# A change to a kernel

A Trainium2 kernel in Tile. Each change is traced through the code before it is run; then its result is given, and at the end why.

## The inputs

The reference program's inputs, by name, type and shape:

~~~text
x: float32 [32, 128, 128]
ctx_1024: float32 [32, 128, 128]
L0_attn_qn_w: float32 [128]
L0_attn_qn_b: float32 [128]
L0_attn_q_w: float32 [128, 128]
L0_attn_q_b: float32 [128]
L0_attn_kvn_w: float32 [128]
L0_attn_kvn_b: float32 [128]
L0_attn_kv_w: float32 [128, 256]
L0_attn_kv_b: float32 [256]
L0_attn_out_w: float32 [128, 128]
L0_attn_out_b: float32 [128]
L0_attn_ln_w: float32 [8]
L0_attn_ln_b: float32 [8]
L0_attn_rh_w: float32 [128, 1]
L0_attn_rh_b: float32 [1]
L0_xattn_w_kv: float32 [128, 2048]
L0_xattn_w_q: float32 [128, 1024]
L0_xattn_w_out1: float32 [1024, 128]
L0_xattn_w_out2: float32 [128, 128]
L0_xattn_gamma: float32 [128]
L0_ffn_router_weight: float32 [16, 128]
L0_ffn_e_bias: float32 [16]
L0_ffn_gate_w: float32 [16, 64, 128]
L0_ffn_up_w: float32 [16, 64, 128]
L0_ffn_down_w: float32 [16, 128, 64]
L0_ffn_sh_gate_w: float32 [128, 128]
L0_ffn_sh_up_w: float32 [128, 128]
L0_ffn_sh_down_w: float32 [128, 128]
L1_attn_w_qkv: float32 [384, 128]
L1_attn_w_out: float32 [128, 128]
L1_attn_sorf_signs: float32 [16, 4, 3, 64]
L1_attn_sorf_scales: float32 [16, 4, 64]
L1_xattn_w_q: float32 [128, 128]
L1_xattn_b_q: float32 [128]
L1_xattn_w_k: float32 [128, 128]
L1_xattn_b_k: float32 [128]
L1_xattn_w_v: float32 [128, 128]
L1_xattn_b_v: float32 [128]
L1_xattn_w_o: float32 [128, 128]
L1_xattn_b_o: float32 [128]
L1_ffn_gate_w: float32 [16, 128]
L1_ffn_expert_bias: float32 [16]
L1_ffn_w1: float32 [16, 128, 128]
L1_ffn_w2: float32 [16, 128, 128]
L1_ffn_w3: float32 [16, 128, 128]
L1_ffn_sw1: float32 [128, 128]
L1_ffn_sw2: float32 [128, 128]
L1_ffn_sw3: float32 [128, 128]
~~~

## The kernel

This version passes the check below. Parts that the changes do not touch are left out, as marked.

~~~python
from contextlib import ExitStack, contextmanager
import numpy as np
import concourse.bass as bass
import concourse.tile as tile
from concourse import mybir
from concourse._compat import with_exitstack
F32 = mybir.dt.float32
I32 = mybir.dt.int32
AF = mybir.ActivationFunctionType
ALU = mybir.AluOpType
AX = mybir.AxisListType
B, S, D = 32, 128, 128
T = B * S
GB = 4
GT = GB * S
NG = T // GT
NH, HD = 16, 8
XC, XD = 8, 64
E = 16
BIG = 1e30
def _constants():
# ... lines 22 to 47 left out
    pair, part = (p % HD) // 2, p % 2
# ... lines 49 to 57 left out
def _swap(w):
    return w.reshape(*w.shape[:-1], -1, 2)[..., ::-1].reshape(w.shape)
def _layout(i):
    col = lambda v: np.asarray(v).reshape(128, 1)
    rows = lambda v, n: np.broadcast_to(np.asarray(v).reshape(1, -1), (128, n))
    chunks = lambda w: w.reshape(-1, 128, w.shape[-1]).transpose(1, 0, 2).reshape(128, -1)
    i = {k: np.asarray(v) for k, v in i.items()}
    kvw, kvb = i["L0_attn_kv_w"], i["L0_attn_kv_b"]
    xkv = i["L0_xattn_w_kv"]
# ... lines 67 to 72 stand in the diff
            "qn_w": col(i["L0_attn_qn_w"]),
            "qn_b": col(i["L0_attn_qn_b"]),
            "kvn_w": col(i["L0_attn_kvn_w"]),
# ... lines 76 to 107 left out
            "tiles": rows(128 * np.arange(8, dtype=np.float32), 8),
# ... lines 109 to 130 left out
        "w0f": {
            "r": i["L0_ffn_router_weight"].T,
            "g": i["L0_ffn_gate_w"].reshape(1024, 128).T,
            "u": i["L0_ffn_up_w"].reshape(1024, 128).T,
            "d": chunks(i["L0_ffn_down_w"].transpose(0, 2, 1).reshape(1024, 128)),
# ... lines 136 to 141 stand in the diff
        "w1f": {
            "r": i["L1_ffn_gate_w"].T,
            "gud": np.stack(
# ... lines 145 to 156 left out
def _spans(pieces):
    out, at = {}, 0
# ... lines 159 to 163 left out
    def __init__(self, tile_, spans):
        self.tile, self.spans = tile_, spans
# ... lines 166 to 172 left out
def general_decoder(ctx: ExitStack, tc: tile.TileContext, ins, spans, out: bass.AP):
    nc = tc.nc
    res = ctx.enter_context(tc.tile_pool(name="res", bufs=1))
    st = ctx.enter_context(tc.tile_pool(name="st", bufs=4))
    psum = ctx.enter_context(tc.tile_pool(name="psum", bufs=1, space=bass.MemoryType.PSUM))
    def sm(shape, name):
        return psum.tile(shape, F32, name=name, tag="sm", bufs=3)
    def sc(shape, name):
        return psum.tile(shape, F32, name=name, tag="sc", bufs=5)
    mm = nc.tensor.matmul
    def load(name, eng, tag=None):
        n = ins[name].shape[1]
        t = res.tile([128, n], F32, name="in_" + name, tag=tag or name)
        eng.dma_start(out=t, in_=ins[name])
        return _Pieces(t, spans[name])
    x = [res.tile([128, GT], F32, name=f"x{g}") for g in range(NG)]
    cx = [res.tile([128, GT], F32, name=f"ctx{g}") for g in range(NG)]
# ... lines 190 to 192 left out
    K = load("const", nc.sync)
# ... lines 194 to 196 left out
    W0X = load("w0x", nc.sync, "wide")
    load_groups(cx, ins["ctx"], nc.sync)
    W0F = load("w0f", nc.sync)
    W1A = load("w1a", nc.sync)
    W1X = load("w1x", nc.sync)
    ident = K["ident"]
    ones = res.tile([128, 128], F32, name="ones")
# ... lines 204 to 209 left out
        tiles = [res.tile(shape, F32, name=f"{name}{k}") for k in range(n)]
        for t in tiles:
            fill(t)
        turn = [0]
# ... lines 214 to 229 left out
        for _ in range(3):
# ... lines 231 to 240 left out
        mm(pc, lhsT=K["center"], rhs=src, start=True, stop=True)
# ... lines 242 to 255 left out
        _, ve = variance(sq, GB, 1e-5)
# ... lines 257 to 262 left out
    def rep(ap, n, at):
        ap = ap.unsqueeze(at)
        shape = list(ap.shape)
        shape[at] = n
        return ap.to_broadcast(shape)
    def values8(src, w, b):
        pv = sm([128, NH, HD], "pval")
        mm(pv, lhsT=src[:, bass.ts(b, S)], rhs=w, start=True, stop=True)
# ... lines 271 to 275 left out
        mm(po, lhsT=w, rhs=aT, start=True, stop=True)
# ... lines 277 to 289 left out
    def grouped(head, per=GB):
        made = {}
        def get(u):
            for h in (u // per, (u + 1) // per):
                if h not in made and h < NG * GB // per:
                    made[h] = head(h)
            return made[u // per]
        return get
    def attention8(wk, head, w_v, bv, scale, finish):
        made, aTs = grouped(head), {}
# ... lines 300 to 347 left out
        wk = phase("l0a")
# ... lines 349 to 450 left out
        wk = phase("l0x")
# ... lines 452 to 485 left out
        made, aTs = grouped(head, HB), {}
        halves = [slice(64 * r, 64 * r + 64) for r in range(2)]
# ... lines 488 to 589 left out
    NBR = 8
    def pick(v, n, k, desc):
        m = v.shape[1]
        eq = st.tile([128, m, n], F32, name=f"eq{n}", bufs=2)
        top = st.tile([128, m], F32, name=f"top{n}", bufs=2)
        for _ in range(k):
            nc.vector.tensor_reduce(top, v, AX.X, ALU.max)
            nc.vector.tensor_tensor(eq, v, rep(top, n, 2), ALU.is_equal)
            nc.vector.tensor_tensor(eq, eq, rep(desc, m, 1), ALU.mult)
            nc.vector.tensor_reduce(top, eq, AX.X, ALU.max)
            nc.vector.tensor_tensor(eq, eq, rep(top, n, 2), ALU.is_equal)
            nc.vector.scalar_tensor_tensor(v, eq, -BIG, v, ALU.mult, ALU.add)
    def picked(v):
        nc.vector.tensor_scalar(v, v, -0.1 * BIG, None, ALU.is_lt)
# ... lines 604 to 609 left out
        pairs = wk.tile([128, NBR * 4, 6], F32, name="pairs", bufs=2)
        for d, at in ((1, 0), (2, 3), (3, 5)):
            w = 4 - d
            nc.vector.tensor_tensor(pairs[:, :, at : at + w], v4[:, :, 0:w], v4[:, :, d:4], ALU.add)
        gs = wk.tile([128, NBR, 4], F32, name="gs", bufs=2)
# ... lines 615 to 621 left out
        den = st.tile([128, NBR], F32, name="den")
# ... lines 623 to 637 left out
        top = st.tile([128, NBR], F32, name="rtop")
# ... lines 639 to 641 left out
        den = st.tile([128, NBR], F32, name="den")
# ... lines 643 to 648 left out
        wk = phase(tag)
        nch = E // per
# ... lines 651 to 653 left out
        hs = [wk.tile([128, GT], F32, name=f"hx{g}", bufs=1) for g in range(NG)]
# ... lines 655 to 689 left out
                sg = wk.tile([128, GT], F32, name="sg", bufs=3)
# ... lines 691 to 708 left out
        wk = phase("l1a")
# ... lines 710 to 714 left out
        mm(p1, lhsT=had, rhs=w1, start=True, stop=True)
# ... lines 716 to 718 left out
        mm(p2, lhsT=had[:, 0:NF], rhs=w2, start=True, stop=True)
# ... lines 720 to 786 left out
        wk = phase("l1x")
# ... lines 788 to 807 left out
    def phase(name):
        return phases[-1].enter_context(tc.tile_pool(name=name, bufs=2, reuse_waits="tile"))
# ... lines 810 to 824 left out
def fast_decoder(ctx: ExitStack, tc: tile.TileContext, ins, spans, out: bass.AP):
    nc = tc.nc
    res = ctx.enter_context(tc.tile_pool(name="res", bufs=1))
    st = ctx.enter_context(tc.tile_pool(name="st", bufs=4))
    edge = ctx.enter_context(tc.tile_pool(name="edge", bufs=1, reuse_waits="tile"))
# ... lines 830 to 834 left out
    sm, sc, sums, quad = (of_psum(tag) for tag in ("sm", "sc", "sums", "quad"))
    last = [None]
    def mm(*args, **kw):
        last[0] = nc.tensor.matmul(*args, **kw)
# ... lines 839 to 845 left out
    def load(name, eng, pool=None):
        n = ins[name].shape[1]
        t = (pool or res).tile([128, n], F32, name="in_" + name, bufs=1)
        eng.dma_start(out=t, in_=ins[name])
        return _Pieces(t, spans[name])
    x = [res.tile([128, GB, D], F32, name=f"x{g}") for g in range(NG)]
    cx = [res.tile([128, GT], F32, name=f"ctx{g}") for g in range(NG)]
# ... lines 853 to 857 left out
    K = load("few", nc.sync)
    F = load("fast", nc.sync, res0)
    ident = K["ident"]
    WIDE = ins["w0x"].shape[1] + ins["w0f"].shape[1]
    def load_wide(eng, *names):
        t = res.tile([128, WIDE], F32, name="wide")
        at, out = 0, []
# ... lines 865 to 872 left out
    (W0X, load_w0x), (W0F, load_w0f), _ = load_wide(nc.sync, "w0x", "w0f")
# ... lines 874 to 894 left out
    halves = {}
    for e in (-0.5, 0.5):
        halves[e] = res.tile([128, 1], F32, name=f"half{len(halves)}")
# ... lines 898 to 907 left out
        tiles = [pool.tile(shape, F32, name=f"{name}{k}", bufs=1) for k in range(n)]
        for t in tiles:
            fill(t)
        turn = [0]
# ... lines 912 to 930 left out
        for _ in range(3):
# ... lines 932 to 948 left out
        parts = st.tile([128, n, 6], F32, name=f"parts{n}")
# ... lines 950 to 955 left out
    def normed(wk, g, mv, r, n=None, second=nc.gpsimd):
        if n is None:
            n = wk.tile([128, GB, D], F32, name="xn", bufs=2)
# ... lines 959 to 965 left out
        pt = sm([128, GB, S], "pxn")
        for b in range(GB):
            nc.tensor.transpose(pt[:, b, :], n[:, b, :], ident)
        pt = pt.rearrange("p b s -> p (b s)")
# ... lines 970 to 987 left out
    def rep(ap, n, at):
        ap = ap.unsqueeze(at)
        shape = list(ap.shape)
        shape[at] = n
        return ap.to_broadcast(shape)
# ... lines 993 to 1008 left out
    def pieces(stage, k):
        made = stage(k)
        if made is not None:
            yield from made
    def steps(*stages, between=(), as_written=None, others=()):
# ... lines 1014 to 1023 left out
        def one(s):
# ... lines 1025 to 1040 left out
            for several in now:
                several = list(several)
# ... lines 1043 to 1056 left out
        for s in range(end if as_written is None else as_written):
            one(s)
        if as_written is not None:
            engines = {getattr(mybir.EngineType, name) for name in ("PE", "DVE", "Activation", "Pool", *others)}
            with tc.manual_schedule(engines=engines):
# ... lines 1062 to 1067 stand in the diff
        AT_BUFS = 2 if checked else 1
        spread = with_ones(wk, 3)
        def weights(u):
            g, b = divmod(u, GB)
            tok = bass.ts(b, S)
            v, qb, k = made[g]
# ... lines 1074 to 1080 left out
            for n in range(2):
                e.append(wk.tile([128, 8, S], F32, name="e", bufs=E_BUFS))
# ... lines 1083 to 1113 left out
        mm(p, lhsT=bv.to_broadcast([128, 128]), rhs=w, start=True, stop=True)
# ... lines 1115 to 1121 left out
        NQ = 3 * D + 1
        spare = wk.tile([128, 8, S], F32, name="e", bufs=E_BUFS).rearrange("p h s -> p (h s)")
        spare = spare[:, 0 : D + 2 * NQ]
# ... lines 1125 to 1127 left out
        raw = fused["w"]
# ... lines 1129 to 1133 left out
        mm(pw, lhsT=fused["center"], rhs=wf, start=True, stop=False)
# ... lines 1135 to 1138 left out
        share = wk.tile([128, 1], F32, name="share", bufs=1)
# ... lines 1140 to 1148 left out
        mm(pm, lhsT=halves[0.5].to_broadcast([128, 128]), rhs=most, start=True, stop=True)
# ... lines 1150 to 1152 left out
        factors, xn, hs, backs, ys, sqs, made = {}, {}, {}, {}, {}, {}, {}
# ... lines 1154 to 1241 left out
        stages = norms, scaled, biased, turn_in, project, head_means, head_squares, head_norms, turn
        return *stages, *attention8(wk, scale, made, F["o0"], False)
    def l0_xattn(wk):
        scale = float(XD**-0.5)
        HB = 2
        HT = HB * S
        halves = [slice(64 * r, 64 * r + 64) for r in range(2)]
        dram = ctx.enter_context(tc.tile_pool(name="l0xd", bufs=3, space=bass.MemoryType.DRAM))
        factors, xn, hs, made, es, vs, avs, recs, shares, o1s, outs = ({} for _ in range(11))
# ... lines 1251 to 1257 left out
        def project(name, w, some=range(0, XC, 2), early=False):
# ... lines 1259 to 1383 left out
    def first_layers(after):
        wk = phase("l0", attention_psum)
        norms, scaled, biased, turn_in, project, head_means, head_squares, head_norms, turn, *stages = l0_attn(wk, load_others)
        weights, average, finish = stages
# ... lines 1388 to 1391 left out
        first = lambda stage: lambda g: stage(wk, g)
# ... lines 1393 to 1401 left out
        steps(
# ... lines 1403 to 1431 left out
            between=[
# ... lines 1433 to 1445 left out
                (lambda _: choose(0, 5), 30, 1, 11),
                (filled, 17, 1, NT // 4),
            ],
# ... lines 1449 to 1473 stand in the diff
        pl = sm([128, 2 * S], "logits")
        for c, rows in enumerate(quarters):
            mm(pl[rows], lhsT=r, rhs=sources[c // 2][:, bass.ts(c % 2, 2 * S)], start=True, stop=True)
        t = wk.tile([128, GT], F32, name=name, bufs=2)[:, 0 : 2 * S]
        nc.scalar.copy(t, pl)
        pt = sm([128, 2, S], "plogits")
# ... lines 1480 to 1486 stand in the diff
        v = wk.tile([128, NBR, E], F32, name="v", bufs=1)
        nc.vector.tensor_tensor(v, s, rep(P["e_bias"], NBR, 1), ALU.add)
        yield
        v4 = v.rearrange("p b (q e) -> p (b q) e", e=4)
        pairs = wk.tile([128, NBR * 4, 6], F32, name="pairs", bufs=1)
        for d, at in ((1, 0), (2, 3), (3, 5)):
            w = 4 - d
            nc.vector.tensor_tensor(pairs[:, :, at : at + w], v4[:, :, 0:w], v4[:, :, d:4], ALU.add)
            yield
# ... lines 1496 to 1508 stand in the diff
        den = st.tile([128, NBR], F32, name="den")
        nc.vector.tensor_reduce(den, v, AX.X, ALU.add)
        yield
        nc.vector.tensor_scalar(den, den, 1e-20, None, ALU.add)
        yield
        nc.vector.reciprocal(den, den)
# ... lines 1515 to 1519 left out
    def greatest(v):
        t = st.tile([128, NBR, E], F32, name=f"eq{E}", bufs=2)
        best, same = t[:, :, 0:8], t[:, :, 8:12]
        for b in range(NBR):
            nc.vector.max(best[:, b], v[:, b])
            if b % 2:
                yield
        nc.vector.tensor_tensor(same, best[:, :, 0:4], best[:, :, 1:5], ALU.is_equal)
        some = off[:, 0 : 4 * NBR].rearrange("p (b k) -> p b k", k=4)
        nc.vector.tensor_tensor(some, some, same, ALU.add)
        yield
        return best
    def route_softmax(lg, wk):
# ... lines 1533 to 1538 left out
        best = yield from greatest(v)
# ... lines 1540 to 1545 left out
        top = st.tile([128, NBR], F32, name="rtop")
# ... lines 1547 to 1552 left out
        den = st.tile([128, NBR], F32, name="den")
        nc.vector.tensor_reduce(den, v, AX.X, ALU.add)
        yield
        nc.vector.reciprocal(den, den)
        yield
        comb = wk.tile([128, NBR, E], F32, name="comb", bufs=1)
# ... lines 1559 to 1565 stand in the diff
        groups = lambda n: range(n * NBR // GB, (n + 1) * NBR // GB)
        xn, hs, combs, choices, weights, shares = {}, {}, {}, {}, {}, {}
        def norm(wk, g):
            xn[g] = yield from norm_factors(g)
# ... lines 1570 to 1576 stand in the diff
            lg = logits(wk, W.wider("r", 32), [hs[g] for g in groups(n)], "xn")
            choices[n] = route(lg, n)
# ... lines 1579 to 1588 stand in the diff
            if n not in combs:
                choose(n)
            comb = combs.pop(n)
            pt = sm([128, S], "pct")
            nc.tensor.transpose(pt, comb.rearrange("p b e -> p (b e)"), ident)
            cT = wk.tile([128, GT], F32, name="xn", bufs=2)[:, 0:S]
            nc.scalar.copy(cT, pt)
            for i, g in enumerate(groups(n)):
                weights[g] = dram.tile([E, GT], F32, name="combined")
                dst = bass.AP(weights[g].tensor, weights[g].offset, [[S, GB], [GT, E], [1, S]])
                nc.sync.dma_start(out=dst, in_=cT[bass.ts(i, GB * E), :])
        def fetch(wk, g):
            cd = weights.pop(g)
            shares[g] = []
            for c in range(0, nch, NS):
                t = wk.tile([128, NS, GT], F32, name="share", bufs=16 // NS)
                shares[g].append(t)
                rows = 128 // per
# ... lines 1607 to 1702 stand in the diff
            self.pool_of_owners = wk
        def two_wide(self):
            return (t.rearrange("p (k b e) -> p k b e", k=4, e=E) for t in self.wide())
# ... lines 1706 to 1716 stand in the diff
            yield
            v = edge.tile([128, NBR, E], F32, name="v", bufs=1)
            nc.vector.tensor_tensor(v, s, rep(P["expert_bias"], NBR, 1), ALU.add)
            yield
            best = yield from greatest(v)
            ones, t = self.two_wide()
            self.ones[n] = ones, t
# ... lines 1724 to 1726 left out
            mask = self.masks[n] = by_rows.tile([128, NBR + 1, E], F32, name="mask", bufs=1)
# ... lines 1728 to 1730 left out
            raw = self.parts[n] = by_rows.tile([128, 4, NBR], F32, name="parts", bufs=len(SETS))
# ... lines 1732 to 1736 left out
            top = st.tile([128, NBR], F32, name="rtop")
# ... lines 1738 to 1742 left out
            den = st.tile([128, NBR], F32, name="den")
            nc.vector.tensor_reduce(den, by_batch, AX.X, ALU.add)
            nc.vector.reciprocal(den, den)
            yield
            nc.vector.tensor_tensor(raw, raw, rep(den, 4, 1), ALU.mult)
        def placed(self, n):
            mask, (ones, picked) = self.masks.pop(n), self.ones.pop(n)
            pp = sm([128, NBR + 1, E], "places")
# ... lines 1751 to 1757 stand in the diff
            tiles = by_rows.tile([128, E], F32, name="expert_tiles", bufs=1)
            small = self.square()
            t = small[:, :, 0:8]
            nc.vector.tensor_tensor(t, rep(pos[:, NBR], 8, 2), rep(self.C["tiles"], E, 1), ALU.is_gt)
            yield
            nc.vector.tensor_reduce(tiles, t, AX.X, ALU.add)
            yield
            ends = by_rows.tile([128, E], F32, name="expert_ends", bufs=1)
            t = small
            nc.vector.tensor_tensor(t, rep(K["desc16"], E, 1), rep(K["desc16"], E, 2), ALU.is_ge)
# ... lines 1768 to 1782 left out
            slots = by_rows.tile([128, 4, NBR], F32, name="slots", bufs=1)
# ... lines 1784 to 1797 left out
            of = self.of[n] = by_rows.tile([128, 1], F32, name="of", bufs=1)
            nc.vector.tensor_reduce(of, ends, AX.X, ALU.add)
            nc.vector.tensor_scalar(of, of, E - 1.0, None, ALU.min)
        def owned(self, n):
            pt = sm([1, S], "powner")
            nc.tensor.transpose(pt, self.of.pop(n), ident)
            self.owners[n] = self.pool_of_owners.tile([1, S], I32, name=f"owner{n}", bufs=1)
            nc.vector.tensor_copy(self.owners[n], pt)
        def way_out(self, n, some):
# ... lines 1807 to 1819 stand in the diff
        wk = phase(tag, mixture_psum)
        tables.later(wk)
        made = stages[-1]
        hs, choices, shares, NS = made["hs"], made["choices"], {}, made["NS"]
        xn, places, parts, owners = tables.xn, tables.places, tables.parts, tables.owners
        factors, held, ys, sgs, outs = ({} for _ in range(5))
        of_set = lambda n: range(n * NBR // GB, (n + 1) * NBR // GB)
        def norm(g):
            factors[g] = yield from norm_factors_by_vector(g)
        def scaled(g):
            xn[g] = wk.tile([128, GB, D], F32, name="xr", bufs=2)
            yield from normed(wk, g, *factors.pop(g), xn[g], nc.vector)
        def turn(g):
            hs[g] = wk.tile([128, GT], F32, name="hx", bufs=2)
# ... lines 1834 to 1836 left out
            t = wk.tile([128, NS, GT], F32, name="share", bufs=E // NS)
# ... lines 1838 to 1840 left out
        def routing(n):
            lg = logits(wk, W.wider("r", 32), [hs[g] for g in of_set(n)], "turned")
            choices[n] = tables.route(lg, n)
            next(choices[n])
        def chosen(n):
            yield from choices.pop(n)
# ... lines 1847 to 1855 left out
            xq = wk.tile([128, 4, D], F32, name="rows", bufs=3)
# ... lines 1857 to 1861 left out
                w = wk.tile([128, 3, S], F32, name="row_weights", bufs=12)
# ... lines 1863 to 1869 left out
        def rows_turned(n, q):
            xq, ws = held[n, q]
            pt = sm([128, 4, S], "prows")
            for j in range(4):
                nc.tensor.transpose(pt[:, j], xq[:, j], ident)
            h = wk.tile([128, 4, S], F32, name="hrows", bufs=2)
            nc.scalar.copy(h, pt)
            e = owner(n, 4 * q + 3, mybir.EngineType.Activation)
            here = W["gud"].rearrange("p (e f) -> p e f", e=E)[:, bass.ds(e, 1), :]
            nc.scalar.copy(ws[3].rearrange("p k f -> p (k f)"), here.rearrange("p e f -> p (e f)"))
            held[n, q] = h, ws
        def rows_up(n, q):
            h, ws = held[n, q]
            pg, pu = sc([128, 4, S], "pg"), sc([128, 4, S], "pu")
            for i, p in enumerate((pg, pu)):
                for j, w in enumerate(ws):
                    mm(p[:, j], lhsT=w[:, i], rhs=h[:, j], start=True, stop=True)
            sg = wk.tile([128, 4, S], F32, name="sgrows", bufs=2)
            nc.scalar.activation(sg, pg, AF.Silu)
            nc.vector.tensor_tensor(sg, sg, pu, ALU.mult)
            held[n, q] = sg, ws
        def rows_down(n, q):
            sg, ws = held.pop((n, q))
            py = sm([128, 4, D], "pyrows")
            for j, w in enumerate(ws):
                mm(py[:, j], lhsT=sg[:, j], rhs=w[:, 2], start=True, stop=True)
            y = wk.tile([128, 4, D], F32, name="yrows", bufs=2)
            nc.scalar.copy(y, py)
            nc.scalar.dma_start(out=four_tiles(rows_out[n], q), in_=y)
        def way_back(n, u):
            outs[n, u] = wk.tile([128, 4, D], F32, name="back", bufs=3)
            for k in range(4):
                nc.gpsimd.indirect_dma_start(
                    out=outs[n, u][:, k],
                    out_offset=None,
                    in_=rows_out[n],
                    in_offset=bass.IndirectOffsetOnAxis(ap=places[n][:, k, u : u + 1], axis=0),
                )
        def added(n, u):
            xb = x[n * NBR // GB + u // GB][:, u % GB, :]
            t = outs.pop((n, u))
            for k in range(4):
                nc.vector.scalar_tensor_tensor(xb, t[:, k], parts[n][:, k, u : u + 1], xb, ALU.mult, ALU.add)
# ... lines 1913 to 1919 left out
            sg = sgs[g, c] = wk.tile([128, GT], F32, name="sg", bufs=4)
# ... lines 1921 to 1936 left out
        dense = [(g, c) for g in range(NG) if g * GB // NBR not in SETS for c in range(E + 1)]
        alone = [(g, E) for g in range(NG) if g * GB // NBR in SETS]
# ... lines 1939 to 1945 left out
        END = NQ + Q + 1
# ... lines 1947 to 1955 left out
        waiting = []
        def ups(s):
            for item in at.get(s, ()):
                chunk_up(*item)
                waiting.append(item)
                yield
                if len(at[s]) > 1 and len(waiting) > 2:
                    chunk_down(*waiting.pop(0))
                    yield
        def downs(s):
            while len(waiting) > (2 if s < Q or END <= s < LAST - 3 else 0):
                chunk_down(*waiting.pop(0))
                yield
        def each(stage, keys):
            return lambda k: stage(*keys[k])
        def several(stage, keys):
            def run(_):
                for k in keys:
                    yield from pieces(stage, k)
            return run
# ... lines 1976 to 2240 left out
    mixture_psum = {"sm": 2, "sc": 4, "sums": 2}
    attention_psum = {"sm": 4, "quad": 1}
    E_BUFS = 6
    def phase(name, banks=plain_psum):
        kinds.clear()
        kinds.update(banks)
        space = bass.MemoryType.PSUM
        psums.append(
            phases[-1].enter_context(tc.tile_pool(name=name + "p", bufs=1, space=space, reuse_waits="tile"))
        )
        return phases[-1].enter_context(tc.tile_pool(name=name, bufs=2, reuse_waits="tile"))
    @contextmanager
    def scope():
        with ExitStack() as stack:
# ... lines 2255 to 2272 stand in the diff
        with scope():
# ... lines 2274 to 2291 stand in the diff
        last_layer("l1f", W1F, mixture1, of_expert, tables)
    bad = nc.values_load(
        flag[0:1, 0:1], min_val=0, max_val=1, skip_runtime_bounds_check_because="a comparison made it"
    )
    return bad
def tile_decoder(tc: tile.TileContext, ins, spans, out: bass.AP):
    bad = fast_decoder(tc, ins, spans, out)
    with tc.If(bad > 0):
        general_decoder(tc, ins, spans, out)
def kernel(**inputs):
    import concourse.bacc as _bacc
    from concourse.bass_utils import run_bass_kernel_spmd as _run
    pieces = {"const": _constants(), **_layout(inputs)}
# ... lines 2305 to 2320 left out
~~~

## The check

Each version is built for the chip and then run in the instruction-level simulator with its race detector on. The run must end, and the outputs must be finite and agree with the reference within bounds. A version can fail by a data race, a semaphore race, a deadlock, NaN or inf, wrong values, a read of memory that it has not written, or a refusal by the build. The simulator fills memory that was never written with NaN and refuses most reads of bytes that still belong to an earlier tile. Tile gives a tile its slot at its first write; tiles of one tag take their slots in the order in which the code first writes them, while other ready work may be reordered; a deadlock over slots is found when the kernel is built. The race detector takes semaphore waits and drains, with what follows from them, as order. Queue order serves between TensorE's matmuls and transposes, except in the row-tile case below; on another engine it does not order a compute instruction's write after an earlier compute instruction's read, whatever the distance. It also counts as data races, when nothing orders them, two engines on one PSUM bank and 32-partition quadrant, reads included; two matmuls from different row tiles of one tiling mode into one bank and quadrant; and two Pool instructions in which different Q7 cores both read or both write the same 16 partitions, the cores being counted from each operand's start partition. A wait on an engine's compute instruction covers its earlier compute instructions. Most reads of SBUF or PSUM bytes last written under another tensor's name are refused, padding included.

## Change 1, to the kernel above

~~~diff
--- before.py
+++ after.py
@@ -67,6 +67,8 @@
     qkv = i["L1_attn_w_qkv"].T
     q1, k1, v1 = qkv[:, :128], qkv[:, 128:256], qkv[:, 256:]
     signs, scales = i["L1_attn_sorf_signs"], i["L1_attn_sorf_scales"]
+    down = i["L0_ffn_down_w"].transpose(2, 0, 1)
+    twice = np.concatenate([down, down], 0)
     pad = lambda a: np.concatenate([a, np.zeros((128 - len(a), a.shape[1]), a.dtype)], 0)
     return {
         "par": {
@@ -136,6 +138,11 @@
             "sg": i["L0_ffn_sh_gate_w"].T,
             "su": i["L0_ffn_sh_up_w"].T,
             "sd": i["L0_ffn_sh_down_w"].T,
+        },
+        "w0e": {
+            "gud": np.concatenate(
+                [i["L0_ffn_gate_w"].transpose(2, 0, 1), i["L0_ffn_up_w"].transpose(2, 0, 1), twice], 2
+            ).reshape(128, -1),
         },
         "w1a": {"qs": _swap(q1), "ks": _swap(k1), "q": q1, "k": k1, "v": v1, "o": i["L1_attn_w_out"].T},
         "w1x": {n: i["L1_xattn_w_" + n].T for n in "qkvo"},
@@ -1062,6 +1069,8 @@
                 for s in range(as_written, end):
                     one(s)
     NU = NG * GB
+    before4 = res.tile([128, 4, 4], F32, name="before4")
+    nc.vector.tensor_tensor(before4, rep(K["desc4"], 4, 1), rep(K["desc4"], 4, 2), ALU.is_gt)
     quarters = [slice(32 * c, 32 * c + 32) for c in range(4)]
     def attention8(wk, scale, made, w, checked=True, sending=NG):
         aTs, recs, es = {}, {}, {}
@@ -1449,25 +1458,6 @@
             as_written=0,
         )
     NBR = 8
-    def pick(v, n, k, desc):
-        m = v.shape[1]
-        eq = st.tile([128, m, n], F32, name=f"eq{n}", bufs=2)
-        top = st.tile([128, m], F32, name=f"top{n}", bufs=2)
-        for _ in range(k):
-            nc.vector.tensor_reduce(top, v, AX.X, ALU.max)
-            yield
-            nc.vector.tensor_tensor(eq, v, rep(top, n, 2), ALU.is_equal)
-            yield
-            nc.vector.tensor_tensor(eq, eq, rep(desc, m, 1), ALU.mult)
-            yield
-            nc.vector.tensor_reduce(top, eq, AX.X, ALU.max)
-            yield
-            nc.vector.tensor_tensor(eq, eq, rep(top, n, 2), ALU.is_equal)
-            yield
-            nc.vector.scalar_tensor_tensor(v, eq, -BIG, v, ALU.mult, ALU.add)
-            yield
-    def picked(v):
-        nc.vector.tensor_scalar(v, v, -0.1 * BIG, None, ALU.is_lt)
     def by_chunk(s):
         return s.rearrange("p (c j) e -> p c j e", j=2)
     def logits(wk, r, sources, name):
@@ -1480,7 +1470,7 @@
         for j in range(2):
             nc.tensor.transpose(pt[:, j], t[:, bass.ts(j, S)], ident)
         return pt.rearrange("p j (c e) -> p c j e", c=4)[:, :, :, 0:E]
-    def route_groups(lg, wk):
+    def pick_groups(lg, wk):
         s = wk.tile([128, NBR, E], F32, name="s", bufs=1)
         nc.scalar.activation(by_chunk(s), lg, AF.Sigmoid)
         yield
@@ -1496,13 +1486,28 @@
         gs = wk.tile([128, NBR, 4], F32, name="gs", bufs=1)
         nc.vector.tensor_reduce(gs.rearrange("p b q -> p (b q)"), pairs, AX.X, ALU.max)
         yield
-        yield from pick(gs, 4, 2, K["desc4"])
-        picked(gs)
+        g_of, g_by = rep(gs, 4, 3), rep(gs, 4, 2)
+        more_ = pairs[:, :, 0:4].rearrange("p (b q) e -> p b q e", q=4)
+        same = st.tile([128, NBR, E], F32, name=f"eq{E}", bufs=2).rearrange("p b (q e) -> p b q e", e=4)
+        nc.vector.tensor_tensor(more_, g_by, g_of, ALU.is_gt)
+        yield
+        nc.vector.tensor_tensor(same, g_by, g_of, ALU.is_equal)
+        yield
+        nc.vector.tensor_tensor(same, same, rep(before4, NBR, 1), ALU.mult)
+        yield
+        nc.vector.tensor_tensor(more_, more_, same, ALU.add)
+        yield
+        nc.vector.tensor_reduce(gs, more_, AX.X, ALU.add)
+        yield
+        nc.vector.tensor_scalar(gs, gs, 1.5, None, ALU.is_lt)
         yield
         nc.vector.tensor_tensor(v4, v4, rep(gs.rearrange("p b q -> p (b q)"), 4, 2), ALU.mult)
         yield
-        yield from pick(v, E, 4, K["desc16"])
-        picked(v)
+        best = yield from greatest(v)
+        return s, v, best
+    def route_groups(lg, wk):
+        s, v, best = yield from pick_groups(lg, wk)
+        nc.vector.tensor_tensor(v, v, rep(best[:, :, 3], E, 2), ALU.is_ge)
         yield
         nc.vector.tensor_tensor(v, v, s, ALU.mult)
         yield
@@ -1559,7 +1564,7 @@
         nc.vector.tensor_tensor(comb, v, rep(den, E, 2), ALU.mult)
         yield
         return comb
-    def mixture(tag, W, route, per, last, weights_of, more={}, kept=lambda g: None):
+    def mixture(tag, W, route, per, more={}, kept=lambda g: None):
         nch = E // per
         NS = 4
         dram = ctx.enter_context(tc.tile_pool(name=tag + "d", bufs=4, space=bass.MemoryType.DRAM))
@@ -1570,7 +1575,7 @@
         def scaled(wk, g):
             xn[g] = yield from normed(wk, g, *xn[g], kept(g))
         def turn(wk, g):
-            pool, bufs = (edge, 2) if g in groups(0) else (wk, 5)
+            pool, bufs = (edge, 2) if g in groups(0) else (wk, 2)
             hs[g] = more[g] if g in more else pool.tile([128, GT], F32, name="hx", bufs=bufs)
             by_feature(xn.pop(g), hs[g])
         def routing(wk, n):
@@ -1579,10 +1584,11 @@
             choose(n, 1)
         def choose(n, some=-1):
             try:
-                while some:
+                while some and n in choices:
                     next(choices[n])
                     some -= 1
             except StopIteration as end:
+                del choices[n]
                 if end.value is not None:
                     combs[n] = end.value
         def send(wk, n):
@@ -1607,96 +1613,226 @@
                 for i in range(per):
                     src = bass.AP(cd.tensor, cd.offset + (c * per + i) * GT, [[0, rows], [per * GT, NS], [1, GT]])
                     nc.sync.dma_start(out=t[bass.ts(i, rows)], in_=src)
-        ys = {}
-        def experts(wk, u):
-            g, half = divmod(u, 2)
-            if half == 0:
+        made = {"hs": hs, "choices": choices, "weights": weights, "shares": shares, "NS": NS}
+        return norm, scaled, turn, routing, choose, send, fetch, made
+    def back_of(tables, rows, n, u, t):
+        for k in range(4):
+            nc.gpsimd.indirect_dma_start(
+                out=t[:, k],
+                out_offset=None,
+                in_=rows[n],
+                in_offset=bass.IndirectOffsetOnAxis(ap=tables.places[n][:, k, u : u + 1], axis=0),
+            )
+    def add_back(tables, n, u, t):
+        xb = x[n * NBR // GB + u // GB][:, u % GB, :]
+        for k in range(4):
+            nc.vector.scalar_tensor_tensor(xb, t[:, k], tables.parts[n][:, k, u : u + 1], xb, ALU.mult, ALU.add)
+    def middle_layer(tag, W, stages, weights_of, tables, more, rooms):
+        wk = phase(tag, mixture_psum)
+        tables.later(wk)
+        made = stages[-1]
+        norm, scaled, turn, routing, _, send, fetch = (lambda k, stage=stage: stage(wk, k) for stage in stages[:7])
+        choose = stages[4]
+        hs, choices, shares, NS = made["hs"], made["choices"], made["shares"], made["NS"]
+        held, ys, sgs, outs = ({} for _ in range(4))
+        nch = E // 2
+        halves = [slice(64 * r, 64 * r + 64) for r in range(2)]
+        also = [lambda k, stage=stage: stage(wk, k) for stage in more]
+        of_set = lambda n: range(n * NBR // GB, (n + 1) * NBR // GB)
+        def rows_of(n, q):
+            xq = wk.tile([128, 4, D], F32, name="rows", bufs=3)
+            nc.sync.dma_start(out=xq, in_=four_tiles(rows0_in[n], q))
+            every = ins["w0e"].rearrange("p (e f) -> p e f", e=E)
+            ws = []
+            for t in range(4 * q, 4 * q + 4):
+                e = nc.values_load(
+                    tables.owners[n][0:1, t : t + 1],
+                    (mybir.EngineType.SP,),
+                    min_val=0,
+                    max_val=E - 1,
+                    skip_runtime_bounds_check_because="a count of ends, limited",
+                )
+                w = wk.tile([128, 2, S], F32, name="row_weights", bufs=12)
+                src = every[:, bass.ds(e, 1), :].rearrange("p e f -> p (e f)")
+                nc.sync.dma_start(out=w.rearrange("p k f -> p (k f)"), in_=src)
+                ws.append(w)
+            held[n, q] = xq, ws
+        def rows_turned(n, q):
+            xq, ws = held[n, q]
+            pt = sm([128, 4, S], "prows")
+            for j in range(4):
+                nc.tensor.transpose(pt[:, j], xq[:, j], ident)
+            h = wk.tile([128, 4, S], F32, name="hrows", bufs=2)
+            nc.scalar.copy(h, pt)
+            held[n, q] = h, ws
+        def rows_up(n, q):
+            h, ws = held[n, q]
+            p = sc([128, 2, 2, S], "pgu")
+            for pair in range(2):
+                for i in range(2):
+                    for r, rows in enumerate(halves):
+                        j = 2 * pair + r
+                        mm(p[rows, i, pair], lhsT=ws[j][:, 0, bass.ts(i, 64)], rhs=h[:, j], start=True, stop=True)
+            sg = wk.tile([128, 2, S], F32, name="sgrows", bufs=2)
+            nc.scalar.activation(sg, p[:, 0], AF.Silu)
+            nc.vector.tensor_tensor(sg, sg, p[:, 1], ALU.mult)
+            held[n, q] = sg, ws
+        def rows_down(n, q):
+            sg, ws = held.pop((n, q))
+            py = [sc([128, 2, D], "pyrows") for _ in halves]
+            for pair in range(2):
+                for r, rows in enumerate(halves):
+                    j = 2 * pair + r
+                    mm(py[r][:, pair], lhsT=sg[rows, pair], rhs=ws[j][rows, 1], start=True, stop=True)
+            y = wk.tile([128, 4, D], F32, name="yrows", bufs=2)
+            for r in range(2):
+                nc.scalar.copy(y[:, r::2], py[r])
+            nc.scalar.dma_start(out=four_tiles(rows0_out[n], q), in_=y)
+        def way_back(n, u):
+            outs[n, u] = rooms[u % 2]
+            back_of(tables, rows0_out, n, u, outs[n, u])
+        def added(n, u):
+            add_back(tables, n, u, outs.pop((n, u)))
+        def chunk_up(g, c):
+            if g not in ys:
                 ys[g] = sums([128, GT], "y")
-            y, h = ys[g], hs[g]
-            for c in range(nch // 2) if half == 0 else range(nch // 2, nch + 1):
-                wg, wu, wd = weights_of(c) if c < nch else (W["sg"], W["su"], W["sd"])
-                pg = sc([128, GT], "pg")
-                mm(pg, lhsT=wg, rhs=h, start=True, stop=True)
-                pu = sc([128, GT], "pu")
-                mm(pu, lhsT=wu, rhs=h, start=True, stop=True)
-                sg = wk.tile([128, GT], F32, name="sg", bufs=4)
-                nc.scalar.activation(sg, pg, AF.Silu)
-                nc.vector.tensor_tensor(sg, sg, pu, ALU.mult)
-                if c < nch:
-                    nc.vector.tensor_tensor(sg, sg, shares[g][c // NS][:, c % NS], ALU.mult)
-                mm(y, lhsT=wd, rhs=sg, start=(c == 0), stop=(c == nch and not last))
-            if half == 0:
-                return
-            t = wk.tile([128, GT], F32, name="y", bufs=2)
-            if last:
-                for b in range(GB):
-                    mm(y[:, bass.ts(b, S)], lhsT=x[g][:, b, :], rhs=ident, start=False, stop=(b == GB - 1))
-                nc.scalar.copy(t, y)
-                nc.scalar.dma_start(out=out[:, bass.ts(g, GT)], in_=t)
-                return
-            nc.scalar.copy(t, y)
+            wg, wu, _ = weights_of(c) if c < nch else (W["sg"], W["su"], None)
+            pg, pu = sc([128, GT], "pg"), sc([128, GT], "pu")
+            for p, w in ((pg, wg), (pu, wu)):
+                mm(p, lhsT=w, rhs=hs[g], start=True, stop=True)
+            sg = sgs[g, c] = wk.tile([128, GT], F32, name="sg", bufs=4)
+            nc.scalar.activation(sg, pg, AF.Silu)
+            nc.vector.tensor_tensor(sg, sg, pu, ALU.mult)
+            if c < nch:
+                nc.vector.tensor_tensor(sg, sg, shares[g][c // NS][:, c % NS], ALU.mult)
+        def chunk_down(g, c):
+            wd = W["sd"] if c == nch else tuple(weights_of(c))[2]
+            first = c == 0 or g * GB // NBR in SETS0
+            mm(ys[g], lhsT=wd, rhs=sgs.pop((g, c)), start=first, stop=(c == nch))
+            if c == nch:
+                done.append(g)
+        def turned_back(g):
+            t = wk.tile([128, GT], F32, name="y", bufs=1)
+            nc.scalar.copy(t, ys.pop(g))
             pt = sm([128, GB, D], "pyt")
             for b in range(GB):
                 nc.tensor.transpose(pt[:, b, :], t[:, bass.ts(b, S)], ident)
             nc.vector.tensor_tensor(x[g], x[g], pt, ALU.add)
-        made = {"hs": hs, "choices": choices, "weights": weights, "NS": NS}
-        return norm, scaled, turn, routing, choose, send, fetch, experts, made
-    def mixture_layer(tag, stages, more=()):
-        wk = phase(tag, mixture_psum)
-        norm, scaled, turn, routing, _, send, fetch, experts = (
-            lambda k, stage=stage: stage(wk, k) for stage in stages[:8]
-        )
-        R = NBR // GB
-        NR = NG // R
-        also = [lambda k, stage=stage: stage(wk, k) for stage in more]
-        def groups(*several):
-            def run(n):
-                for g in range(n * R, (n + 1) * R):
-                    for stage in several:
-                        yield from pieces(stage, g)
+        dense = [(g, c) for g in range(NG) if g * GB // NBR not in SETS0 for c in range(nch + 1)]
+        alone = [(g, nch) for g in range(NG) if g * GB // NBR in SETS0]
+        quads = [(n, q) for n in SETS0 for q in range(QUADS)]
+        NQ = len(quads)
+        Q = 13
+        at, todo = {}, dense + alone
+        s = 0
+        while todo:
+            at[s] = [todo.pop(0) for _ in range(min(len(todo), 1 if Q <= s < Q + NQ else 2))]
+            s += 1
+        LAST = max(s + 1, Q + NQ + 1)
+        waiting, done = [], []
+        def ups(s):
+            for item in at.get(s, ()):
+                chunk_up(*item)
+                waiting.append(item)
+                yield
+                if len(waiting) > 2:
+                    chunk_down(*waiting.pop(0))
+                    yield
+        def downs(s):
+            while len(waiting) > (2 if s < LAST - 2 else 0):
+                chunk_down(*waiting.pop(0))
+                yield
+        def ends(s):
+            while done:
+                turned_back(done.pop(0))
+                yield
+        def each(stage, keys):
+            return lambda k: stage(*keys[k])
+        def several(stage, keys):
+            def run(_):
+                for k in keys:
+                    yield from pieces(stage, k)
             return run
+        def chosen(n, some):
+            while some and n in choices:
+                choose(n, 1)
+                some -= 1
+                yield
+        n1, n2, n3 = 1, 3, 2
+        once = lambda stage, k, s: (lambda _: stage(k), s, 1, 1)
+        to_send = lambda n: [(n, [(u, k) for k in range(4)]) for u in range(NBR)]
+        batches = lambda n: [(n, u) for u in range(NBR)]
+        norm_, scaled_, turn_ = ({n: several(stage, of_set(n)) for n in (1, 2, 3)} for stage in (norm, scaled, turn))
+        routing_ = {n: (lambda _, n=n: routing(n)) for n in (1, 2, 3)}
+        some_of = lambda n, some: (lambda k: chosen(n, some[k]))
         steps(
-            (lambda _: groups(norm, scaled)(1), 0, 1, 1),
-            (lambda n: groups(norm, scaled)(n + 2), 2, 4, NR - 2),
-            (also[0], 10, 1, 1),
-            (fetch, 0, 1, 1),
-            (lambda _: groups(turn)(1), 0, 1, 1),
-            (also[5], 18, 1, 1),
-            (also[4], 14, 1, 1),
-            (lambda n: groups(turn)(n + 2), 2, 4, NR - 2),
-            (lambda n: fetch(2 * n + 3), 4, 4, NR - 1),
-            (lambda n: routing(n + 1), 0, 4, NR - 1),
-            (lambda _: fetch(1), 2, 1, 1),
-            (lambda n: send(n + 1), 3, 4, NR - 1),
-            (lambda n: stages[4](n + 1), 0, 4, NR - 1),
-            (experts, 0, 1, 2 * NG),
-            (lambda n: fetch(2 * n + 2), 3, 4, NR - 1),
-            (also[1], 10, 1, 1),
-            (also[3], 13, 1, 1),
-            (also[2], 11, 1, 1),
+            once(fetch, 0, 0),
+            once(fetch, 1, 2),
+            once(fetch, 4, 7),
+            once(fetch, 5, 10),
+            once(fetch, 6, 15),
+            once(fetch, 7, 24),
+            (turn_[n1], 0, 1, 1, norm_[n1], scaled_[n1]),
+            (turn_[n2], 4, 1, 1, norm_[n2], scaled_[n2]),
+            (turn_[n3], 2, 1, 1, norm_[n3], scaled_[n3]),
+            (routing_[n1], 0, 1, 1),
+            (routing_[n2], 6, 1, 1),
+            (routing_[n3], 3, 1, 1),
+            once(send, n3, 6),
+            once(send, n2, 9),
+            once(tables.owned, n1, 4),
+            (each(rows_turned, quads), Q, 1, NQ),
+            (ups, 0, 1, LAST),
+            (each(rows_down, quads), Q + 1, 1, NQ),
+            (downs, 0, 1, LAST),
+            (each(rows_up, quads), Q, 1, NQ),
+            (ends, 0, 1, LAST + 1),
+            (also[0], 14, 1, 1),
+            (also[5], 22, 1, 1),
+            (also[4], 18, 1, 1),
+            (also[3], 17, 1, 1),
+            (also[1], 14, 1, 1),
+            (also[2], 15, 1, 1),
+            between=[
+                (norm_[n1], 0, 1, 1),
+                (scaled_[n1], 0, 1, 1),
+                (some_of(n1, (14, 14, -1)), 0, 1, 3, routing_[n1]),
+                once(tables.placed, n1, 3),
+                (each(tables.way_out, to_send(n1)), 3, 1, NBR),
+                (norm_[n2], 2, 1, 1),
+                (scaled_[n2], 3, 1, 1),
+                (norm_[n3], 1, 1, 1),
+                (scaled_[n3], 2, 1, 1),
+                (some_of(n2, (10, 10, -1)), 6, 1, 3, routing_[n2]),
+                (some_of(n3, (10, 10, -1)), 3, 1, 3, routing_[n3]),
+                (each(rows_of, quads), Q - 1, 1, NQ),
+                (each(way_back, batches(n1)), Q + QUADS + 2, 1, NBR),
+                (each(added, batches(n1)), Q + QUADS + 3, 1, NBR),
+            ],
+            as_written=0,
+            others=("SP",),
         )
     SETS = (0, 2, 3)
     NT = 4 * NBR + E
     QUADS = NT // 4 - 1
     in_dram = ctx.enter_context(tc.tile_pool(name="tables", bufs=1, space=bass.MemoryType.DRAM))
+    SETS0 = (1,)
     rows_in, rows_out = (
         {n: in_dram.tile([NT * S, D], F32, name=f"{name}{n}") for n in SETS} for name in ("rows_in", "rows_out")
+    )
+    rows0_in, rows0_out = (
+        {n: in_dram.tile([NT * S, D], F32, name=f"{name}{n}") for n in SETS0} for name in ("rows0_in", "rows0_out")
     )
     def four_tiles(t, q):
         return t[bass.ts(q, 4 * S), :].rearrange("(p t) f -> p t f", t=4)
     def filled(q):
-        for n in SETS:
-            nc.sync.dma_start(out=four_tiles((rows_in if q < QUADS else rows_out)[n], q), in_=rep(ident, 4, 1))
+        for t in (rows0_in if q < QUADS else rows0_out, rows_in if q < QUADS else rows_out):
+            for n in t:
+                nc.sync.dma_start(out=four_tiles(t[n], q), in_=rep(ident, 4, 1))
     class Tables:
-        def __init__(self, spare, C):
-            self.C = C
+        def __init__(self, C, homes, rows, wide, thin, pool):
+            self.C, self.homes, self.rows, self.wide, self.thin, self.pool_of_owners = C, homes, rows, wide, thin, pool
             self.xn, self.ones, self.masks, self.parts, self.places, self.of, self.owners = ({} for _ in range(7))
-            self.one = by_rows.tile([128, 1], F32, name="one")
-            nc.vector.memset(self.one, 1.0)
-            self.spare = spare[:, 0 : NBR * D].rearrange("p (g b f) -> p g b f", b=GB, f=D)
-            self.wide = lambda: [cx[i] for i in (2, 3)]
-            self.thin = lambda: cx[4][:, 0 : E * E]
-            self.pool_of_owners = by_rows
         def later(self, wk):
             self.wide = lambda: [wk.tile([128, 4 * NBR * E], F32, name=f"wide{i}", bufs=1) for i in range(2)]
             self.thin = lambda: wk.tile([128, E * E], F32, name="thin", bufs=1)
@@ -1706,11 +1842,31 @@
         def square(self):
             return self.thin().rearrange("p (a b) -> p a b", b=E)
         def kept(self, g):
-            if g < 2:
-                self.xn[g] = self.spare[:, g]
-            elif g * GB // NBR in SETS:
-                self.xn[g] = cx[g - 2].rearrange("p (b f) -> p b f", f=D)
+            if g in self.homes:
+                self.xn[g] = self.homes[g]
             return self.xn.get(g)
+        def route_groups(self, lg, n, wk):
+            ones, t = self.two_wide()
+            self.ones[n] = ones, t
+            s, v, best = yield from pick_groups(lg, wk)
+            for k in range(4):
+                nc.vector.tensor_tensor(ones[:, k], v, rep(best[:, :, k], E, 2), ALU.is_equal)
+                yield
+            mask = self.masks[n] = by_rows.tile([128, NBR + 1, E], F32, name="mask", bufs=1)
+            nc.vector.memset(mask[:, NBR], 0.0)
+            nc.vector.tensor_tensor(mask[:, 0:NBR], v, rep(best[:, :, 3], E, 2), ALU.is_ge)
+            yield
+            raw = self.parts[n] = by_rows.tile([128, 4, NBR], F32, name="parts", bufs=len(SETS))
+            nc.vector.tensor_tensor(t, ones, rep(s, 4, 1), ALU.mult)
+            yield
+            nc.vector.tensor_reduce(raw, t, AX.X, ALU.add)
+            yield
+            den = st.tile([128, NBR], F32, name="den")
+            nc.vector.tensor_reduce(den, raw.rearrange("p k b -> p b k"), AX.X, ALU.add)
+            nc.vector.tensor_scalar(den, den, 1e-20, None, ALU.add)
+            nc.vector.reciprocal(den, den)
+            yield
+            nc.vector.scalar_tensor_tensor(raw, raw, 2.5, rep(den, 4, 1), ALU.mult, ALU.mult)
         def route(self, lg, n):
             s = edge.tile([128, NBR, E], F32, name="s", bufs=1)
             nc.vector.tensor_copy(by_chunk(s), lg)
@@ -1751,7 +1907,7 @@
             mm(pp, lhsT=self.C["below"], rhs=mask, start=True, stop=False)
             for b in range(NBR):
                 rhs = rep(mask[:, b], NBR - b, 1)
-                mm(pp[:, b + 1 :], lhsT=self.one.to_broadcast([128, 128]), rhs=rhs, start=False, stop=(b == NBR - 1))
+                mm(pp[:, b + 1 :], lhsT=one.to_broadcast([128, 128]), rhs=rhs, start=False, stop=(b == NBR - 1))
             pos = by_rows.tile([128, NBR + 1, E], F32, name="pos", bufs=1)
             nc.vector.tensor_copy(pos, pp)
             yield
@@ -1807,13 +1963,14 @@
             for u, k in some:
                 b, g = u % GB, n * NBR // GB + u // GB
                 sent = nc.gpsimd.indirect_dma_start(
-                    out=rows_in[n],
+                    out=self.rows[n],
                     out_offset=bass.IndirectOffsetOnAxis(ap=self.places[n][:, k, u : u + 1], axis=0),
                     in_=self.xn[g][:, b],
                     in_offset=None,
                 )
-                tc.declare_no_dep(sent.ins, group=f"rows{n}", reason="rows of different places")
-                tc.add_to_no_dep_group(f"rows{n}", sent.ins)
+                of_rows = f"{self.rows[n].tensor.name}"
+                tc.declare_no_dep(sent.ins, group=of_rows, reason="rows of different places")
+                tc.add_to_no_dep_group(of_rows, sent.ins)
                 nc.gpsimd.nop()
                 yield
     def last_layer(tag, W, stages, of_expert, tables):
@@ -2255,18 +2412,24 @@
             phases.append(stack)
             yield stack
     flag = res.tile([1, 1], I32, name="flag")
+    homes0 = {g: W0X.tile[:, bass.ts(g - 2, GT)].rearrange("p (b f) -> p b f", b=GB) for g in range(2, 6)}
+    tables0 = Tables(None, homes0, rows0_in, None, None, None)
     mixture0 = mixture(
         "l0f",
         W0F,
-        lambda lg, _: route_groups(lg, edge),
+        lambda lg, n: tables0.route_groups(lg, n, edge) if n in SETS0 else route_groups(lg, edge),
         2,
-        False,
-        lambda c: (W0F[k][:, bass.ts(c, 128)] for k in "gud"),
+        {g: W0X.tile[:, bass.ts(g + 2, GT)] for g in range(2, 6)},
+        tables0.kept,
     )
     with scope():
         first_layers(mixture0)
     first_only.close()
     by_rows = ctx.enter_context(tc.tile_pool(name="by_rows", bufs=1, reuse_waits="tile"))
+    C = load("last", nc.sync, by_rows)
+    one = by_rows.tile([128, 1], F32, name="one")
+    nc.vector.memset(one, 1.0)
+    tables0.C = C
     with tc.tile_pool(name="l1early", bufs=1, reuse_waits="tile") as early:
         late = []
         W1A, W1X, L = (load(name, nc.sync, early) for name in ("w1a", "w1x", "later"))
@@ -2274,18 +2437,24 @@
             stages = []
             def l1_setup(_, k):
                 stages.extend(l1_attn(early, late))
-            mixture_layer(
+            middle_layer(
                 "l0f",
+                W0F,
                 mixture0,
+                lambda c: (W0F[k][:, bass.ts(c, 128)] for k in "gud"),
+                tables0,
                 (l1_setup, *(lambda _, k, i=i: stages[i](k) for i in range(5))),
+                (homes0[2], homes0[3]),
             )
         (W1F, load_w1f), spare = load_wide(nc.sync, "w1f")
         load_w1f()
-        C = load("last", nc.sync, by_rows)
-        tables = Tables(spare, C)
+        spare = spare[:, 0 : NBR * D].rearrange("p (g b f) -> p g b f", b=GB, f=D)
+        homes = {0: spare[:, 0], 1: spare[:, 1]}
+        homes.update((g, cx[g - 2].rearrange("p (b f) -> p b f", f=D)) for g in range(4, NG))
+        tables = Tables(C, homes, rows_in, lambda: [cx[2], cx[3]], lambda: cx[4][:, 0 : E * E], by_rows)
         of_expert = lambda c: (W1F["gud"][:, bass.ts(3 * c + i, 128)] for i in range(3))
         route = lambda lg, n: tables.route(lg, n) if n in SETS else route_softmax(lg, edge)
-        mixture1 = mixture("l1f", W1F, route, 1, True, of_expert, {2: cx[0], 3: cx[1], 4: cx[4], 5: cx[5]}, tables.kept)
+        mixture1 = mixture("l1f", W1F, route, 1, {2: cx[0], 3: cx[1], 4: cx[4], 5: cx[5]}, tables.kept)
         with scope():
             second_layers(stages, early, late, mixture1, tables)
     with scope():
~~~

### Trace

1. Hunks in order.
   - `w0e`: a new DRAM input, gate, up and doubled down per expert.
   - `before4`: a new 64-byte `res` tile.
   - `pick` and `picked` go. `pick_groups` ranks groups by counting and calls `greatest` (`eq16` in `st`, `off`).
   - `mixture` loses `experts`; `hx` goes 5 to 2; `choose` deletes ended generators.
   - `middle_layer`: a new schedule, tags `rows`, `row_weights`, `hrows`, `sgrows`, `yrows`, `y`, PSUM `sm` 2, `sc` 4, `sums` 2.
   - `SETS0`, `rows0_in/out`, `filled` for both.
   - `Tables` takes `C`, homes, rows, `wide`, `thin` and a pool; `route_groups` is new; `one` and `C` move into `by_rows` earlier.
   - The `W0X` columns serve as `homes0`, as `more` and as rooms.

2. Layout of `w0e`. `g` is `gate_w.reshape(1024, 128).T`, so gate is [16,64,128] and its transpose(2,0,1) is [128,16,64]. Down goes through `transpose(0, 2, 1).reshape(1024, 128)`, so it is [16,128,64]; transpose(2,0,1) gives [64,16,128], doubled to 128 rows. The last axis is 64+64+128 = 256, which equals the tile `[128, 2, S]`. Plane 0 holds gate and up, plane 1 holds down on both halves. Consistent.

3. Group choice. `more_[b,q,e]` is gs[e] > gs[q], and `same` is equality times desc[e] > desc[q], that is e before q. The sum is the rank of q, and `gs < 1.5` keeps ranks 0 and 1. `more_` overwrites `pairs` only after the reduce into `gs` read it. `same` covers all 16 columns before use. The mask is then `v >= best[3]`, four experts barring ties, and ties add to `off`. Where `off` is made is left out.

4. Are the `eq16` and edge tiles enough? Each routing takes two `eq16` tiles. Set 1 runs at steps 0-2, set 2 at 3-5, set 3 at 6-8, each ending with -1, so none overlap. `s`, `v`, `gs` and `comb` with one buffer follow the same turns: send(2) at 6 is before the new `comb` of set 3 at step 8.

5. Do the homes hit live weights? `homes0` is columns 0..2047 of `W0X.tile`, `more` is 2048..4095. `WIDE` is w0x + w0f. `w1f` has 16 + 6144 + 384 = 6544 columns, and the earlier code took 1024 more of its spare, so WIDE is at least 7568. w0f is 16 + 3072 + 384 = 3472. Hence w0x is at least 4096, and both uses stay inside it. Its readers belong to l0 attention, before `middle_layer`; the tile is one name, so the accesses are tracked.

6. Rooms: `way_back` writes `homes0[2]` and `homes0[3]` from step 13+11+2 = 26. `way_out` read them at steps 3-10. `hs[2]` and `hs[3]`, needed by the last `alone` items, are columns 2048..3071, not the rooms. Room u%2 is rewritten at 28+u, after `added(u)` at 27+u. Closed.

7. Tag `xn` (2 slots) in the l0f pool could deadlock: groups 6 and 7 hold both from `scaled_[n2]` at step 3 until `turn_[n2]` at 4, while `routing_[n3]` at 3 also wants one. Routing is the first main stage of that step, and in `between` the placing and sending of set 1 come before `scaled_[n2]`. So its `t` is written first; xn[6] takes the other slot; xn[7] waits for transposes already ahead on PE. The exact interleaving sits in left-out lines; on the printed order it closes. The sends at 6 and 9 come after the turn at 4.

8. Expert schedule. `dense` is 6 groups of 9 = 54 items, `alone` is 2. Steps 0-12 take 26 items, 13-23 take 11, 24-33 take 19, so LAST = 35.
   - `share` has four slots, two per group. fetch(4) at 7 needs g0, over at step 4. fetch(5) at 10 needs g1, over at 8. fetch(6) at 15 needs g4, whose item 25 is at 12. fetch(7) at 24 needs g5, whose item 34 is at 21.
   - `combined` is a DRAM tile: 6 and 7 are written at step 9, after 0 and 1 are fetched at 0 and 2.
   - `sg` has four, and at most three are waiting.

9. The tail on `sums`. At step 33 `ups` appends item 55 and runs the down of (7,8); `downs` then drains (2,8) and (3,8). ys[2] takes the slot of ys[6]. ys[3] needs ys[7] released by the ACT copy in `turned_back(7)`, possibly written later. That copy depends on the PE down already ahead and on `y`, whose earlier transposes are also ahead on PE. PE waits for ACT while ACT does not wait for that PE matmul, so there is no cycle.

10. Row pipeline. Loads are at 12+q, turn and up at 13+q, down at 14+q. `row_weights` has 12, four per quad; quad q reuses those of q-3, whose down is at 11+q. `rows` 3, `hrows` 2 and `sgrows` 2 hold. Owners are made at step 4 from `of` of step 3, and `later` set the pool. `rows0_in` was filled for q < 11 and `rows0_out` tile group 11 was filled; the rest is written by `rows_down` before step 26.

11. PE placement. `rows_up` writes `p[rows, i, pair]`: K = 128, 64 columns at start partition 0 or 64, one bank. Each matmul is a group of its own; the Trainium skill's PSUM page says `first_mm` clears bits and not data, so values survive. `rows_down` uses K = 64 at partitions 0 or 64, two row tiles. Would they meet in one bank, which the same page calls a collision? `py` is one `sc` tile per half, so no; a later reuse of the slot waits for the ACT copy. `y[:, r::2]` receives j = 2*pair + r, matching `ws[j]`. The vector multiply has one PSUM input.

12. Tables. `raw * 2.5 * 1/den` needs den with 1e-20 added, as done. `one` and `C` are written before `middle_layer`. `parts` has 3 slots for four sets over the kernel; the l0 one is last read by `added`. `wide` is None until `later(wk)` runs, before routing. `homes` for the last layer gives the same places as before (spare 0,1 and cx[2..5]). The scatter's no-dependency group is named per tensor and its rows are distinct slots.

13. Space: the l0f pool grows. Removed: three `hx`, one `y`, 8 KiB. Added: rows 6, row_weights 12, hrows 4, sgrows 2, yrows 4, wide 4, thin 1, owner 0.5, so net about 25.5 KiB. The full total cannot be formed from the printed lines. The unpacking of `after` in `first_layers` is left out too.

14. Weighing. No printed line gives a fault. The riskiest new accesses are the row-tiled `rows_down`, closed by `py = [sc(...) for _ in halves]`, and the `xn` slots at step 3, closed by routing being written first. Remaining doubt is space and the interleaving in `steps`. The forecast is that the version should pass.

Verdict before the run: it passes the check (chance of passing: 77 in 100).

### Result

The version passed the check.

## Why change 1 passed

A near version deadlocked:

~~~text
DeadlockException: Deadlock detected!
Tile wide_7977 (needed by I-7978, InstDMACopy from kernel.py::877) is waiting for a slot of tag 'wide' (without tag= or offset=, a tile's tag is its name) of pool 'res' (bufs=1); all of that tag's slots are held by wide_90.
Tile share_7236 (needed by I-7237, InstDMACopy from kernel.py::1615) is waiting for a slot of tag 'share' (without tag= or offset=, a tile's tag is its name) of pool 'l0f' (bufs=4); all of that tag's slots are held by share_6716, share_6862, share_6865, share_7233.
If the tiles on a line above must be live at the same time, raise bufs= for their tag or give some of them another tag.
[cut]
~~~

From that version to this one:

~~~diff
--- before.py
+++ after.py
@@ -1770,7 +1770,7 @@
             once(fetch, 1, 2),
             once(fetch, 4, 7),
-            once(fetch, 5, 9),
-            once(fetch, 6, 13),
-            once(fetch, 7, 18),
+            once(fetch, 5, 10),
+            once(fetch, 6, 15),
+            once(fetch, 7, 24),
             (turn_[n1], 0, 1, 1, norm_[n1], scaled_[n1]),
             (turn_[n2], 4, 1, 1, norm_[n2], scaled_[n2]),
~~~

The place most easily broken is the ring of `share` slots. `fetch` makes two tiles per group and `bufs=16 // NS` gives four slots, so only two groups fit at once. Group 5 is items 27 to 35, and steps 13 to 23 take one item each. Its first tile (c 0 to 3) is read at steps 14 to 17 and its second (c 4 to 7) at steps 18 to 21.

The near version had `once(fetch, 7, 18)`. At step 18 one slot of group 5 is free and the other is not. The message fits this: `share_7236` waits while `share_7233`, likely its partner, holds a slot beside `share_6716` (likely group 5's second tile) and `share_6862` and `share_6865` (likely group 6). SP is in the written order through `others=("SP",)`, so the later `rows_of` loads stand behind the blocked fetch. PE's `rows_turned` needs those loads and precedes the matmuls that feed the remaining reads of group 5, which likely closes the cycle. The `wide` line is likely a consequence.

`once(fetch, 7, 24)` comes after step 21 and before the first use by group 7, item 45 at step 28. The moves of `fetch` 5 and 6 were not needed by this count: their slots were last read at steps 8 and 12, before 9 and 13 (not run alone). The rule on waiting for a slot comes from the message; the counts come from the code.

The trace in hindsight. The forecast was right. Step 8 decided it: "fetch(7) at 24 needs g5, whose item 34 is at 21" recounts correctly, as do 54 and 2 items, LAST = 35, and steps 8 and 12 for the earlier fetches. Step 14 named `rows_down` and the `xn` slots as riskiest and passed over `share`, the tag on which the near version failed. Step 7 rested on interleaving in left-out lines of `steps`, and step 13 left the space total open; its net 25.5 KiB recounts. The pass settles for the check that the space fits, that the `xn` order has no deadlock, and that the unpacking in `first_layers` works. It settles nothing about a chip.

To carry over. When a hand-written step schedule prefetches into a fixed ring of slots on an ordered queue, recount per tile the step of the last read that frees each slot, including stretches where the pace drops to one item per step, and check that the fetch comes after it and before its own first use.
